# A change to a kernel

A Trainium2 kernel in raw Bass. Each change is traced through the code before it is run; then its result is given, and at the end why.

## The inputs

From the reference program:

~~~python
kernel_name = 'mk_perceiver_d1_seqx_r2_0635d6'
~~~

The reference program's inputs, by name, type and shape:

~~~text
x: float32 [32, 32, 1024]
ctx_512: float32 [32, 257, 256]
L0_xattn_Wq: float32 [1024, 1024]
L0_xattn_Wkv_expand: float32 [2048, 256]
L0_xattn_Wout: float32 [1024, 1024]
L0_attn_nu_log: float32 [128]
L0_attn_theta_log: float32 [128]
L0_attn_B_re: float32 [128, 1024]
L0_attn_B_im: float32 [128, 1024]
L0_attn_C_re: float32 [1024, 128]
L0_attn_C_im: float32 [1024, 128]
L0_attn_D: float32 [1024]
L0_ffn_in_gamma: float32 [1024]
L0_ffn_in_beta: float32 [1024]
L0_ffn_agg_w: float32 [1024, 1024]
L0_ffn_agg_b: float32 [1024]
L0_ffn_pn_gamma: float32 [1024]
L0_ffn_pn_beta: float32 [1024]
L0_ffn_d1_w: float32 [1024, 4096]
L0_ffn_d1_b: float32 [4096]
L0_ffn_d2_w: float32 [4096, 1024]
L0_ffn_d2_b: float32 [1024]
L0_ffn_bc_w: float32 [1024, 1024]
L0_ffn_bc_b: float32 [1024]
L0_ffn_gate_w: float32 [1024, 1024]
L0_ffn_gate_b: float32 [1024]
L0_ffn_out_gamma: float32 [1024]
L0_ffn_out_beta: float32 [1024]
~~~

## The kernel

This version passes the check below. Parts that the changes do not touch are left out, as marked.

~~~python
from contextlib import ExitStack
import concourse.bass as bass
from concourse import mybir
F32 = mybir.dt.float32
I32 = mybir.dt.int32
ALU = mybir.AluOpType
ACT = mybir.ActivationFunctionType
AX = mybir.AxisListType
P = 128
BANK = 512
TWO_PI = 6.283185307179586
MASKED = -1.0e38
# ... lines 13 to 16 left out
        self.sem, self.n, self.term = sem, 0, 0
# ... lines 18 to 26 left out
def build(nc, x, xT, ctxT_d, wkT_d, wvT_d, wqT_d, woT_d, bT_d, cT_d, nu_log, theta_log, Dskip,
          in_gamma, in_beta, agg_w, agg_b, pn_gamma, pn_beta, d1_w, d1_b, d2_w, d2_b,
          bc_w, bc_b, gate_w, gate_b, out_gamma, out_beta, out):
    NB, SQ, D = x.shape
# ... lines 31 to 33 left out
    KD, KL = D // P, L // P
# ... lines 35 to 42 left out
    STEPS = 4
    assert SQ == 32 and P == NST and L == 2 * P and W4 == 256 and H4 == 2 * BANK and TG * P == BANK
    x_t = x.rearrange("b s d -> (b s) d").rearrange("(g p) d -> g p d", p=P)
    out_t = out.rearrange("b s d -> (b s) d").rearrange("(g p) d -> g p d", p=P)
    with ExitStack() as ctx:
        mem = ctx.enter_context(nc.sbuf_tensor("mem", [P, 53200], F32))
        ps = ctx.enter_context(nc.psum_tensor("ps", [P, 8 * BANK], F32))
        top = [0]
        def take(cols, at=None):
            lo = top[0] if at is None else at
            if at is None:
                top[0] += cols
            assert lo + cols <= 53200, lo + cols
            return mem[:, lo:lo + cols]
        def shaped(ap, **dims):
            return ap.rearrange("p (" + " ".join(dims) + ") -> p " + " ".join(dims), **dims)
        SLOT = 2 * D
        R_WQ = 0
        R_WKV = KD * D
        R_O = R_WKV + KL * 2 * D
        R_WO = R_O + G * D
        R_BC = R_WO + KD * D
        R_T = R_BC + 4 * D
        wqT = shaped(take(KD * D, R_WQ), q=4, k=KD, n=2 * P)
        wkT = shaped(take(2 * D, R_WKV), h=4, k=KL, n=2 * P)
        wvT = shaped(take(2 * D, R_WKV + 2 * D), k=KL, n=D)
        x_all = shaped(take(G * D, R_O), g=G, d=D)
        oT = shaped(take(G * D, R_O), g=G, k=KD, t=P)
        xcT = [shaped(take(KD * BANK, R_WO + g * KD * BANK), k=KD, t=BANK) for g in range(2)]
        woT = shaped(take(KD * D, R_WO), k=KD, n=D)
        ctxT = [shaped(take(KL * BANK, R_BC + 2 * D + g * KL * BANK), k=KL, t=BANK) for g in range(2)]
        bT = shaped(take(2 * D, R_BC), c=2, k=KD, n=NST)
        cT = shaped(take(2 * D, R_BC + 2 * D), c=2, n=D)
        gw = shaped(take(KD * D, R_WQ), k=KD, n=D)
        kT = shaped(take(4 * D, R_T), c=KD, t=BANK)
        v = shaped(take(4 * D, R_T + 4 * D), t=TG, n=D)
        R_U = R_T + 8 * D
        top[0] = R_U
        qT = shaped(take(4 * D), c=KD, t=BANK)
        soft = [shaped(take(HEADS * SQ), h=HEADS, k=SQ) for _ in range(2)]
        probsT = shaped(take(HEADS * P), h=HEADS, q=P)
        QUAD, TOK = KD // 2, 2 * P
        sum_at = [[R_BC + i * BANK for i in range(3)],
                  [R_O + 4 * D + i * BANK for i in range(3)],
                  [R_O + 4 * D + (3 + i) * BANK for i in range(3)],
                  [R_O + 7 * D, R_O + 7 * D + BANK, R_BC + 3 * BANK]]
        wq_sum = [[shaped(take(BANK, at), k=QUAD, n=P) for at in row] for row in sum_at]
        lo, hi = slice(0, QUAD), slice(QUAD, KD)
        early, late = slice(0, TOK), slice(TOK, BANK)
        x_sum = [[shaped(take(D, R_U + (4 + i) * D), k=QUAD, t=TOK) for i in range(3)],
                 [xcT[0][:, lo, early], xcT[0][:, lo, late], xcT[0][:, hi, early]]]
        x_in = take(D, R_U)
        xd = take(D, R_U + D)
        x2 = take(D, R_U + 2 * D)
        xd_last = take(D, R_U + 3 * D)
        x1 = take(D, R_U + 4 * D)
        x1n = take(D, R_U + 5 * D)
        x1nT = shaped(take(D, R_U + 6 * D), k=KD, t=P)
        top[0] = R_U + 7 * D
        R_STATE = top[0]
        state = [shaped(take(2 * BT * 48), c=2, b=BT, t=48) for _ in range(2)]
        stmp = shaped(take(2 * P), c=2, b=BT, t=SQ)
        R_H = top[0]
        hT = shaped(take(2 * P), c=2, b=BT, t=SQ)
        R_SKIP = top[0]
        dskip = take(D)
        diag = shaped(take(BANK, R_SKIP), t=TG, n=P)
        q_first, q_u2, q_u3 = take(TOK, R_H - TOK), take(TOK, R_H), take(TOK, R_SKIP + BANK)
        soft.append(shaped(take(HEADS * SQ, R_STATE), h=HEADS, k=SQ))
        zst = take(D, R_U)
        zT = shaped(take(D, R_U + D), k=KD, t=P)
        hid = take(H4, R_T + D)
        hidT = shaped(take(H4, R_T + D), c=H4 // P, m=P)
        th = take(W4, R_U + 4 * D)
        thb = take(W4, R_U + 4 * D + W4)
        tn = take(W4, R_U + 4 * D + 2 * W4)
# ... lines 119 to 125 stand in the diff
        h_last = shaped(take(2 * NB, R_T + D + BANK + W4 + 2 * SQ), c=2, b=NB)
        last_sum = shaped(take(4 * BT, R_T + D + BANK + W4 + 2 * SQ + 2 * NB), w=2, c=2, b=BT)
        row_pick = take(2 * NB - BT, R_T + D + BANK + W4 + 2 * SQ + 2 * NB + 4 * BT)
        d1_bias = take(H4, R_SKIP)
        spread = shaped(take(G * P, R_U), g=G, t=P)
        back = shaped(take(G * 2 * D, R_O), t=G, w=2 * D)
        x_back, gate_back = back[:, :, 0:D], back[:, :, D:2 * D]
        t_junk = take(D, R_WQ)
        t_c = [take(D, R_WQ + (1 + i) * D) for i in range(2)]
        t_gamma = take(D, R_BC)
        t_beta = take(D, R_BC + D)
        R_SPENT = top[0]
        packed = {n: take(W4) for n in ("in_g", "in_b", "agg_b", "bare", "pn_g", "pn_b", "d2_b")}
        packed["bc_b"] = take(W4, R_SKIP)
        ident = take(P)
        same_row = take(P)
        R_EARLY = top[0]
        ones = take(P)
        causal = take(SQ)
        mx, rs, ri = (take(HEADS) for _ in range(3))
        mv8 = shaped(take(2 * G), g=G, c=2)
        veps8, rs8, power8 = (take(G) for _ in range(3))
        top[0] = R_EARLY + W4
        group_mask = take(NJ)
        small = take(160)
        mvz = shaped(take(2 * G), g=G, c=2)
# ... lines 152 to 166 stand in the diff
        s6 = shaped(small[:, 0:12], a=2, c=6)
        mv = small[:, 12:14]
        veps = small[:, 14:15]
        rstd = small[:, 15:16]
        power = small[:, 16:17]
        ssm = small[:, 65:85]
        apow = shaped(small[:, 85:100], l=5, c=3)
        gam = small[:, 100:101]
        s6x = shaped(small[:, 17:29], a=2, c=6)
        mvx = small[:, 29:31]
        s6f = small[:, 101:107]
        s24 = shaped(small[:, 107:131], j=NJ, c=6)
        ssmk = small[:, 131:133]
        powers8 = small[:, 133:141]
        half = small[:, 141:142]
        scratch = small[:, 142:143]
        vz = small[:, 144:152]
        t_sum = [small[:, 152 + e:153 + e] for e in range(2)]
        t_nm = [small[:, 154 + e:155 + e] for e in range(2)]
        t_ssd = [small[:, 156 + e:157 + e] for e in range(2)]
        t_rs = [small[:, 158 + e:159 + e] for e in range(2)]
        x2_d = nc.dram_tensor("x2_spill", [G, P, D], F32, kind="Internal").ap()
        gate_d = nc.dram_tensor("gate_spill", [G, P, D], F32, kind="Internal").ap()
        def bank(i, cols=BANK):
            return ps[:, i * BANK:i * BANK + cols]
        TA, TB = bank(0), bank(1)
        def sem(name):
            return ctx.enter_context(nc.semaphore(name))
        const_ready = sem("const_ready")
        warm_ready = sem("warm_ready")
        ssm_in = sem("ssm_in")
        gam_ready = sem("gam_ready")
        ssm_pool = sem("ssm_pool")
        ssm_act = sem("ssm_act")
        ssm_arg = sem("ssm_arg")
        dve_chain = sem("dve_chain")
        pool_chain = sem("pool_chain")
        ctx_in = [sem(f"ctx_in{g}") for g in range(2)]
        wk_in = [sem(f"wk_in{h}") for h in range(4)]
        wv_in = sem("wv_in")
        xs_in = [sem(f"xs_in{g}") for g in range(2)]
        xT_in = [sem(f"xT_in{g}") for g in range(2)]
        wq_in = [sem(f"wq_in{q}") for q in range(4)]
        wo_in = sem("wo_in")
        b_in, c_in = sem("b_in"), sem("c_in")
        c_negated = sem("c_negated")
        state_zero = sem("state_zero")
        mean_diag, mean_full, xc_ready = sem("mean_diag"), sem("mean_full"), sem("xc_ready")
        v8_ready, rs_ready = sem("v8_ready"), sem("rs_ready")
        proj_full, proj_evac = sem("proj_full"), sem("proj_evac")
        wq_sums, x_sums = sem("wq_sums"), sem("x_sums")
        q_full, q_read = sem("q_full"), sem("q_read")
        first_copied = sem("first_copied")
        probs_zero = sem("probs_zero")
        x_loaded = sem("x_loaded")
        dskip_loaded = sem("dskip_loaded")
        a_full, a_free = sem("a_full"), sem("a_free")
        b_full, b_free = sem("b_full"), sem("b_free")
        var_ready = sem("var_ready")
        rstd_ready = sem("rstd_ready")
        o_full, o_evac = sem("o_full"), sem("o_evac")
        s_full, s_read = sem("s_full"), sem("s_read")
        shifted_ready = sem("shifted_ready")
        exp_ready = sem("exp_ready")
        pT_ready = sem("pT_ready")
        y_full, y_read = sem("y_full"), sem("y_read")
        x1n_ready = sem("x1n_ready")
        xd_ready = sem("xd_ready")
        bu_full, bu_evac = sem("bu_full"), sem("bu_evac")
        h_ready = sem("h_ready")
        c_full, c_read = sem("c_full"), sem("c_read")
        par_loaded = sem("par_loaded")
        gbias_loaded, dbias_loaded = sem("gbias_loaded"), sem("dbias_loaded")
        gw_loaded, bcb_loaded = sem("gw_loaded"), sem("bcb_loaded")
# ... lines 241 to 247 stand in the diff
        z_ready = sem("z_ready")
        hsum_ready, hid_ready = sem("hsum_ready"), sem("hid_ready")
# ... lines 250 to 256 stand in the diff
        gate_stored = sem("gate_stored")
        gate_in, x2_in = ([sem(f"{name}{i}") for i in range(G)] for name in ("gate_in", "x2_in"))
        gamma_ready = sem("gamma_ready")
        bc_ready = sem("bc_ready")
        tail_in = sem("tail_in")
        bb_full, bb_read = sem("bb_full"), sem("bb_read")
        sum_ready, nm_ready, ssd_ready, rs_done, c_ready = (sem(n) for n in ("sum_ready", "nm_ready", "ssd_ready", "rs_done", "c_ready"))
        xb_full = sem("xb_full")
        fin_ready = sem("fin_ready")
        xd_half, bzero = sem("xd_half"), sem("bzero")
        zshift_ready = sem("zshift_ready")
        passed_dve, passed_pe = sem("passed_dve"), sem("passed_pe")
        out_done = sem("out_done")
        block = ctx.enter_context(nc.Block())
        K0, V0, K1, V1, PROJ = 0, KD, 2 * KD, 3 * KD, 4 * KD
        NP = KD // 2
        P1, P6, P7, P5, P2, P4, P3 = range(1, 8)
        U2, U3, C22, U4, C11, C21, C12 = range(1, 8)
        Q_END = 7 * 2 * NP
        def q_bank(p, product):
            return bank((1, 2, 3, 0)[(7 * p + product - P1) % 4], TOK)
        def score_bank(t, e):
# ... lines 279 to 286 stand in the diff
        FIRST = [8, 42, 66, 96, 123]
        GAPS = [(2, 0, 1)] + [(2, 2, 1)] * (STEPS - 1)
        HID_A, HID_B = 11, 18
        def gates_after(step, q):
            first = FIRST[step] + sum(GAPS[step])
            return first + (q + 1) * (FIRST[step + 1] - first) // PIECES
        def half_done(step, q):
            u = gates_after(step, q)
# ... lines 295 to 301 stand in the diff
            return shaped(slot, j=NJ, n=BANK) if q < D1P else shaped(slot, j=2, n=D)
        @block.sync
        def _(sp):
            sp.dma_start(ctxT[0], ctxT_d[0]).then_inc(ctx_in[0], 16)
            sp.dma_start(x_all[:, 0:TG, :], x_t[0:TG].rearrange("g p d -> p g d")).then_inc(xs_in[0], 16)
            sp.dma_start(wvT, wvT_d).then_inc(wv_in, 16)
            sp.dma_start(xcT[0], xT[0]).then_inc(xT_in[0], 16)
            for q in range(2):
                sp.dma_start(wqT[:, q], wqT_d[q]).then_inc(wq_in[q], 16)
            sp.dma_start(x_all[:, TG:G, :], x_t[TG:G].rearrange("g p d -> p g d")).then_inc(xs_in[1], 16)
            for q in range(2, 4):
                sp.dma_start(wqT[:, q], wqT_d[q]).then_inc(wq_in[q], 16)
            sp.dma_start(xcT[1], xT[1]).then_inc(xT_in[1], 16)
            sp.dma_start(ctxT[1], ctxT_d[1]).then_inc(ctx_in[1], 16)
            for name, w in (("in_g", in_gamma), ("in_b", in_beta), ("agg_b", agg_b), ("pn_g", pn_gamma),
                            ("pn_b", pn_beta), ("d2_b", d2_b)):
                for j in range(NJ):
                    sp.dma_start(packed[name][32 * j:32 * j + 32, :],
                                 w[None, j * W4:(j + 1) * W4].broadcast_to([32, W4])).then_inc(par_loaded, 16)
            sp.wait_ge(q_full, Q_END)
            sp.dma_start(woT, woT_d).then_inc(wo_in, 16)
            sp.dma_start(bT, bT_d).then_inc(b_in, 16)
            sp.wait_ge(q_read, Q_END)
            sp.dma_start(dskip, Dskip[None, :].broadcast_to([P, D])).then_inc(dskip_loaded, 16)
            sp.wait_ge(proj_full, PROJ)
            sp.dma_start(cT, cT_d).then_inc(c_in, 16)
            def load_resident(r, signal):
                sp.dma_start(as_piece(resident[r], RESIDENT_Q[r]), piece_source(RESIDENT_Q[r])).then_inc(signal, 16)
            sp.wait_ge(s_full, G)
            sp.dma_start(x_in, x_t[0, :, :]).then_inc(x_loaded, 16)
            sp.dma_start(gate_bias, gate_b[None, :].broadcast_to([P, D])).then_inc(gbias_loaded, 16)
            sp.dma_start(shaped(ring[0], j=2, n=D), agg_w[0]).then_inc(slot_in[0], 16)
            def store_x2(g):
                sp.wait_ge(c_read, 2 * g + 3)
                sp.dma_start(x2_d[g, :, :], x2).then_inc(x2_stored, 16)
            def next_x(g):
                sp.wait_ge(y_read, 2 * g)
# ... lines 339 to 360 stand in the diff
            for j in range(NJ):
# ... lines 362 to 368 stand in the diff
                for i, part in enumerate(parted):
# ... lines 370 to 376 stand in the diff
                    sp.dma_start(as_piece(ring[m % RING], q), piece_source(q)).then_inc(slot_in[m % RING], 16)
                    m += 1
# ... lines 379 to 405 stand in the diff
                if t < G - 1:
                    sp.wait_ge(gate_stored, 16 * (2 * t + 3))
                    sp.dma_start(gate_back[:, t, :], gate_d[t, :, :]).then_inc(gate_in[t], 16)
                sp.dma_start(x_back[:, t, :], x2_d[t, :, :]).then_inc(x2_in[t], 16)
            for t in range(2):
                bring_back(t)
            sp.wait_ge(slot_used, used_to(STEPS - 1, PIECES - 1))
            for t in range(2, 4):
                bring_back(t)
            sp.wait_ge(bc_full, 1)
            for t in range(4, G):
                bring_back(t)
            for t in range(G):
                sp.wait_ge(fin_ready, 2 * t + 2)
                sp.dma_start(out_t[t, :, :], x_back[:, t, :]).then_inc(out_done, 16)
            sp.wait_ge(out_done, 16 * G)
        @block.gpsimd
        def _(pool):
            chain = Count(pool_chain)
            def then(instruction):
                pool.wait_ge(pool_chain, chain.one(instruction))
            def ones_where_zero(ap, base, pattern, fill=1.0):
                return nc.gpsimd.affine_select(out=ap, in_=ap, compare_op=ALU.not_equal, fill=fill, base=base,
                                               pattern=pattern, channel_multiplier=1)
            then(nc.gpsimd.memset(ident, 0.0))
            then(ones_where_zero(ident, 0, [[-1, P]]))
            then(nc.gpsimd.memset(power8, -0.5))
            nc.gpsimd.memset(ones, 1.0).then_inc(const_ready, 1)
            quad = shaped(probsT[:, 0, :], j=BT, k=SQ)
            then(nc.gpsimd.memset(quad, 0.0))
            then(nc.gpsimd.affine_select(out=quad, in_=quad, compare_op=ALU.is_ge, fill=MASKED, base=0,
                                         pattern=[[-SQ, BT], [-1, SQ]], channel_multiplier=1))
            for j in range(BT):
                then(nc.gpsimd.tensor_copy(causal[32 * j:32 * j + 32, :], quad[32 * j:32 * j + 32, j, :]))
            then(nc.gpsimd.memset(power, -0.5))
            then(nc.gpsimd.memset(powers8, -0.5))
            then(nc.gpsimd.memset(half, 0.5))
            nc.gpsimd.memset(group_mask, 0.0).then_inc(const_ready, 1)
            def power_of(dst, src, exponent):
                return nc.gpsimd.tensor_tensor(dst, src, exponent, ALU.pow)
            for g in range(2):
                tiles = slice(g * TG, (g + 1) * TG)
                pool.wait_ge(v8_ready, g + 1)
                power_of(rs8[:, tiles], veps8[:, tiles], power8[:, tiles]).then_inc(rs_ready, 1)
            pool.wait_ge(const_ready, 2)
            for j in range(NJ):
                then(nc.gpsimd.memset(group_mask[32 * j:32 * j + 32, j:j + 1], 1.0))
            then(nc.gpsimd.memset(same_row, 0.0))
            for m in range(1 - NJ, NJ - 1):
                then(ones_where_zero(same_row, 32 * m, [[-1, P]]))
            ones_where_zero(same_row, 32 * (NJ - 1), [[-1, P]]).then_inc(const_ready, 1)
            pool.wait_ge(q_full, 7 * NP)
            nc.gpsimd.memset(probsT, 0.0).then_inc(probs_zero, 1)
            pool.wait_ge(ssm_pool, 1)
            power_of(gam, ssm[:, 12:13], half).then_inc(gam_ready, 1)
            def residual(g, xd=xd):
                pool.wait_ge(var_ready, g + 1)
                power_of(rstd, veps, power).then_inc(rstd_ready, 1)
                if xd is not xd_last and g:
                    pool.wait_ge(c_read, 2 * g + 1)
                if g == 0:
                    pool.wait_ge(dskip_loaded, 16)
                pool.wait_ge(x1n_ready, g + 1)
                nc.gpsimd.tensor_tensor(xd, x1n, dskip, ALU.mult).then_inc(xd_half, 1)
                pool.wait_ge(xd_half, g + 1)
                nc.gpsimd.tensor_tensor(xd, xd, x1, ALU.add).then_inc(xd_ready, 1)
            pool.wait_ge(s_full, G)
            then(nc.gpsimd.memset(h_last, 0.0))
            then(nc.gpsimd.memset(th_old, 0.0))
            then(nc.gpsimd.memset(row_pick, 0.0))
            ones_where_zero(row_pick[:, NB - BT:NB], 1 - SQ, [[-SQ, BT]]).then_inc(pick_ready, 1)
            pool.wait_ge(pT_ready, G)
            for u in state:
                nc.gpsimd.memset(u, 0.0).then_inc(state_zero, 1)
# ... lines 480 to 491 left out
            for step in range(1, STEPS):
                deviation(G + 2 + step)
            pool.wait_ge(b_full, 2 * G + STEPS)
# ... lines 495 to 499 left out
            pool.wait_ge(slot_used, used_to(STEPS - 1, PIECES - 1))
# ... lines 501 to 508 left out
        def _(act):
# ... lines 510 to 653 left out
            for step in range(STEPS):
# ... lines 655 to 679 left out
        def _(dve):
# ... lines 681 to 998 left out
                then(nc.vector.bn_aggr(mvx, s6x))
                chain.one(nc.vector.tensor_copy(mvz[:, g, :], mvx))
            def add_states(g, first):
                dve.wait_ge(xd_ready, g + 1)
                if not first:
                    dve.wait_ge(x2_stored, 16 * g)
                for n in range(2):
                    add_half(g, n, xd, 4)
                state_stats(g)
            def z_variances(lo, hi):
                dve.wait_ge(dve_chain, chain.n)
                ts(vz[:, lo:hi], mvz[:, lo:hi, 1], LN_EPS, None, ALU.add).then_inc(zv_ready, 1)
            def z_shifts(lo, hi, n):
                dve.wait_ge(zr_ready, n)
                then(tt(zshift[:, lo:hi], mvz[:, lo:hi, 0], zscale[:, lo:hi], ALU.mult))
                ts(zshift[:, lo:hi], zshift[:, lo:hi], -1.0, None, ALU.mult).then_inc(zshift_ready, 1)
            shifted(4)
            weights(4)
            turned_weights(4)
            shifted(5)
            shifted(6)
            weights(5)
            turned_weights(5)
            weights(6)
            turned_weights(6)
            shifted(7)
            weights(7)
            turned_weights(7)
            residual(0, 0)
            residual(0, 1)
            dve.sem_inc(c_read, 1)
            dve.wait_ge(o_full, 2 * G)
            norm(x1n, x1, 0).then_inc(x1n_ready, 1)
            dve.wait_ge(c_in, 16)
            nc.vector.tensor_scalar_mul(cT[:, 1, :], cT[:, 1, :], -1.0).then_inc(c_negated, 1)
            for g in range(1, G):
                bank_b(x1nT[:, 4:8, :])
                dve.wait_ge(xd_ready, g)
                residual(g, 0)
                recurrence(g - 1)
                residual(g, 1)
                if g < G - 1:
                    add_states(g - 1, g == 1)
                if g == 2:
                    last_weights()
                if g == OLD:
                    z_variances(0, OLD)
            z_shifts(0, OLD, 1)
            bank_b(x1nT[:, 4:8, :])
            add_states(G - 2, False)
            dve.sem_inc(g_read, 2)
            dve.sem_inc(gate_stored, 16)
            B.n += 1
            last_state()
            level(0)
            st_n = Count(st_in)
            def row_stats(src, factor, eps):
                then(nc.vector.bn_stats(s6f, src))
                st_n.one(tt(s24, s6f[:, None, :].broadcast_to([P, NJ, 6]),
                            group_mask[:, :, None].broadcast_to([P, NJ, 6]), ALU.mult))
                dve.wait_ge(st_full, st_n.n)
                settled()
                then(nc.vector.bn_aggr(mv, bank(7)[:, 0:24]))
                ts(veps, mv[:, 1:2], factor, eps, ALU.mult, ALU.add).then_inc(var_ready, 1)
            def row_norm(src, gamma, beta, n):
                then(stt(tn, src, mv[:, 0:1], gamma, ALU.subtract, ALU.mult))
                dve.wait_ge(rstd_ready, n + 1)
                stt(tn, tn, rstd, beta, ALU.mult, ALU.add).then_inc(tn_ready, 1)
            dve.wait_ge(par_loaded, 16 * 6 * NJ)
            dve.wait_ge(old_loaded, 16 * NJ)
            dve.wait_ge(const_ready, 3)
            dve.wait_ge(cl_full, 1)
            then(tt(th, bank(6)[:, 0:W4], th_old, ALU.add))
            row_stats(th, 1.0 + FFN_EPS, LN_EPS * FFN_EPS)
# ... lines 1073 to 1079 stand in the diff
                to = gate_out if t < G - 1 else gate_back[:, t, h]
                dve.wait_ge(g_full, 2 * t + n + 1)
                if t < G - 1:
                    dve.wait_ge(gate_stored, 16 * (2 * t + n + 1))
                tt(to, bank(4 + n), gate_bias[:, h], ALU.add).then_inc(g_read, 1)
            def hidden_sum(step, i):
                h = slice(i * BANK, (i + 1) * BANK)
                dve.wait_ge(slot_used, used_to(step, (i + 1) * KD - 1))
                tt(hid[:, h], bank(2 + i), d1_bias[:, h], ALU.add).then_inc(hsum_ready, 1)
            def half_gate(step, q):
                t, n = half_done(step, q)
                gate_sum(t, n)
                if n and t + 1 < G:
                    bank_b(zT[:, 4:8, :])
            dve.wait_ge(gbias_loaded, 16)
            dve.wait_ge(dbias_loaded, 16 * NJ)
            for step in range(STEPS):
                row_stats(th, 1.0, FFN_EPS)
                row_norm(th, packed["pn_g"], packed["pn_b"], step + G + 1)
                if step == 0:
                    dve.wait_ge(x2_stored, 16 * (G - 1))
                    for n in range(2):
                        add_half(G - 1, n, xd_last, 2)
                    gate_sum(0, 0)
                then(tt(thb, th, packed["d2_b"], ALU.add))
                if step == 0:
                    state_stats(G - 1)
                    z_variances(OLD, G)
                for q in range(PIECES):
                    if q == KD:
                        hidden_sum(step, 0)
                    if q == 2 * KD:
                        hidden_sum(step, 1)
                        if step == 0:
                            z_shifts(OLD, G, 2)
                    if q == HID_B:
                        bank_b(hidT[:, 4:8, :])
                    if half_done(step, q):
                        half_gate(step, q)
                dve.wait_ge(slot_used, used_to(step, PIECES - 1))
                then(tt(th, bank(6)[:, 0:W4], thb, ALU.add))
            nc.vector.tensor_copy(tn, th).then_inc(tn_ready, 1)
            dve.wait_ge(bc_full, 1)
            dve.wait_ge(bzero, 1)
            dve.wait_ge(bcb_loaded, 16 * NJ)
            for j in range(NJ):
                r = slice(32 * j, 32 * j + 32)
                last = tt(bcast[r, j, :], bank(6)[r, 0:W4], packed["bc_b"][r, :], ALU.add)
            last.then_inc(bc_ready, 1)
            gate_sum(G - 1, 1)
            def gated(t, n):
                h = slice(n * BANK, (n + 1) * BANK)
                if n == 0:
                    dve.wait_ge(gate_in[t], 16) if t < G - 1 else dve.wait_ge(tanh_ready, 2 * G - 1)
                dve.wait_ge(bb_full, 2 * t + n + 1)
                stt(gate_back[:, t, h], gate_back[:, t, h], 1.0, bank(2 + 2 * (t % 2) + n), ALU.add, ALU.mult)\
                    .then_inc(bb_read, 1)
            def summed(t):
                dve.wait_ge(x2_in[t], 16)
                dve.wait_ge(bb_read, 2 * t + 2)
                if t >= 2:
                    dve.wait_ge(nm_ready, t - 1)
                stt(gate_back[:, t, :], x_back[:, t, :], zscale[:, t:t + 1], gate_back[:, t, :], ALU.mult, ALU.add,
                    accum_out=t_sum[t % 2]).then_inc(sum_ready, 1)
            def minus_mean(t):
                dve.wait_ge(sum_ready, t + 1)
                if t >= 2:
                    dve.wait_ge(ssd_ready, t - 1)
                    dve.wait_ge(c_ready, t - 1)
                ts(t_nm[t % 2], t_sum[t % 2], -1.0 / D, None, ALU.mult).then_inc(nm_ready, 1)
            def centred(t):
                dve.wait_ge(nm_ready, t + 1)
                if t >= 2:
                    dve.wait_ge(fin_ready, 2 * t - 2)
# ... lines 1154 to 1179 left out
        def _(pe):
# ... lines 1181 to 1459 left out
                project(g, 1)
                outputs(g - 1, False)
            transpose_x1n(G - 1)
            inputs(G - 1)
            pe.wait_ge(const_ready, 3)
            used = Count(slot_used)
            turned = {}
            gate_next = [0]
            def z_transposes(t):
                pe.wait_ge(z_ready, t + 1)
                bank_a(*cols(zst, 0, 1, 2, 3))
                bank_b(*cols(zst, 4, 5, 6, 7))
                turned[t] = (A.n, B.n)
            def gates(count):
                for _ in range(count):
                    t, u = divmod(gate_next[0], 2 * KD)
                    n, k = divmod(u, KD)
                    gate_next[0] += 1
                    if u == 0:
                        pe.wait_ge(a_free, turned[t][0])
                        pe.wait_ge(b_free, turned[t][1])
                    if k == 0:
                        pe.wait_ge(g_read, 2 * t + n + 1)
                    for j in range(NJ):
                        r = slice(32 * j, 32 * j + 32)
                        last = nc.tensor.matmul(bank(4 + n)[r, :], zT[:, k, r], gw[:, k, n * BANK:(n + 1) * BANK],
                                                start=(k == 0), stop=(k == KD - 1))
                    if k == KD - 1:
                        last.then_inc(g_full, 1)
                    if u == 2 * KD - 1 and t + 1 < G:
                        z_transposes(t + 1)
            def stats(n):
                pe.wait_ge(st_in, n)
                nc.tensor.matmul(bank(7)[:, 0:24], same_row, small[:, 107:131], start=True, stop=True)\
                    .then_inc(st_full, 1)
            def transposed_thought(n):
                pe.wait_ge(tn_ready, n)
                bank_a(*cols(tn, 0, 1))
                return A.n
            def streamed(m):
                pe.wait_ge(slot_in[m % RING], 16 * (m // RING + 1))
            def rows_product(n, chunks):
                for c in range(2):
                    k = 2 * n + c
                    for j in range(NJ):
                        last = nc.tensor.matmul(bank(6)[32 * j:32 * j + 32, 0:W4],
                                                tT[:, k % 2, 32 * (k // 2):32 * (k // 2) + 32],
                                                chunks[:, c, j * W4:(j + 1) * W4],
                                                start=(k == 0), stop=(k == KD - 1))
                return last
            def last_tokens():
                def rows(j):
                    return bank(6)[32 * j:32 * j + 32, 0:W4]
                pe.wait_ge(pick_ready, 1)
                pe.wait_ge(bu_evac, G + 1)
                pe.wait_ge(c_read, 2 * G - 1)
                pe.wait_ge(xd_ready, G)
                for j in range(NJ):
                    nc.tensor.matmul(rows(j), row_pick[:, BT:BT + NB], x2[:, j * W4:(j + 1) * W4], start=True, stop=False)
                for j in range(NJ):
                    nc.tensor.matmul(rows(j), row_pick[:, 0:NB], xd_last[:, j * W4:(j + 1) * W4], start=False, stop=False)
                pe.wait_ge(hl_ready, 2)
                for c in range(2):
                    for j in range(NJ):
                        last = nc.tensor.matmul(rows(j), h_last[:, c, :], cT[:, c, j * W4:(j + 1) * W4],
                                                start=False, stop=(c == 1))
                last.then_inc(cl_full, 1)
            pe.wait_ge(gw_loaded, 16)
            z_transposes(0)
            gates(2)
            last_tokens()
            gates(2)
            stats(1)
            gates(3)
# ... lines 1534 to 1552 stand in the diff
                if step == 0:
                    outputs(G - 1, True, 2)
                gates(GAPS[step][1])
                turned_thought = transposed_thought(step + 2)
                gates(GAPS[step][2])
                pe.wait_ge(a_free, turned_thought)
                for q in range(PIECES):
                    if q == HID_A:
                        pe.wait_ge(hid_ready, 2 * step + 1)
                        bank_a(*cols(hid, 0, 1, 2, 3))
                        first_half = A.n
                    if q == HID_B:
                        pe.wait_ge(hid_ready, 2 * step + 2)
                        bank_b(*cols(hid, 4, 5, 6, 7))
                        second_half = B.n
                    if q in RESIDENT_Q:
                        if step == 0 and q in arrival:
                            pe.wait_ge(*arrival[q])
                        piece = None if q == PARTED_Q else as_piece(resident[RESIDENT_Q.index(q)], q)
                    else:
                        streamed(m)
                        piece = as_piece(ring[m % RING], q)
                        m += 1
                    if q < D1P:
                        i, k = divmod(q, KD)
                        if step == 0 and k == 0:
                            pe.wait_ge(c_read, 2 * G + i)
                        for j in range(NJ):
                            last = nc.tensor.matmul(bank(2 + i)[32 * j:32 * j + 32, :],
                                                    tT[:, k % 2, 32 * (k // 2):32 * (k // 2) + 32],
                                                    piece[:, j, :], start=(k == 0), stop=(k == KD - 1))
                    else:
                        c, jp = divmod(q - D1P, 2)
                        if c == 0 and jp == 0:
                            pe.wait_ge(a_free, first_half)
                        if c == H4 // P // 2 and jp == 0:
                            pe.wait_ge(b_free, second_half)
                        for jj in range(2):
                            j = 2 * jp + jj
                            for n in range(NJ):
                                last = nc.tensor.matmul(bank(6)[32 * n:32 * n + 32, 0:W4],
                                                        hidT[:, c, 32 * j:32 * j + 32],
                                                        parted_cols(jj * D + n * W4) if q == PARTED_Q
                                                        else piece[:, jj, n * W4:(n + 1) * W4],
                                                        start=(c == 0 and j == 0), stop=(q == PIECES - 1 and jj == 1))
                    if q not in RESIDENT_Q:
                        used.one(last)
                    gates(gates_after(step, q) - gates_after(step, q - 1))
            gates(2)
            turned_thought = transposed_thought(STEPS + 2)
            gates(1)
            pe.wait_ge(a_free, turned_thought)
            for n in range(AGG):
                pe.wait_ge(bc_in[n], 16)
                last = rows_product(n, shaped(bc_slot[n], j=2, n=D))
            last.then_inc(bc_full, 1)
            gates(2)
            pe.wait_ge(bc_ready, 1)
            pe.wait_ge(b_free, B.n)
            def broadcast(t):
                for n in range(2):
                    if t >= 2:
                        pe.wait_ge(bb_read, 2 * t - 3 + n)
                    nc.tensor.matmul(bank(2 + 2 * (t % 2) + n), spread[:, t, :],
                                     bcast.rearrange("p j n -> p (j n)")[:, n * BANK:(n + 1) * BANK],
                                     start=True, stop=True).then_inc(bb_full, 1)
            def skipped(t):
                pe.wait_ge(x2_in[t], 16)
                for n in range(2):
                    h = slice(n * BANK, (n + 1) * BANK)
                    if t >= 2:
                        pe.wait_ge(fin_ready, 2 * t - 3 + n)
                    to = bank((0, 6)[t % 2] + n)
                    nc.tensor.matmul(to, ident, x_back[:, t, h], start=True, stop=False)
                    nc.tensor.matmul(to, ident, t_beta[:, h], start=False, stop=True).then_inc(xb_full, 1)
# ... lines 1628 to 1679 left out
~~~

## The check

Each version is built for the chip and then run in the instruction-level simulator with its race detector on. The run must end, and the outputs must be finite and agree with the reference within bounds. A version can fail by a data race, a semaphore race, a deadlock, NaN or inf, wrong values, a read of memory that it has not written, or a refusal by the build. The simulator fills memory that was never written with NaN and refuses most reads of bytes that still belong to an earlier tile. The race detector takes semaphore waits and drains, with what follows from them, as order. Queue order serves between TensorE's matmuls and transposes, except in the row-tile case below; on another engine it does not order a compute instruction's write after an earlier compute instruction's read, whatever the distance. It also counts as data races, when nothing orders them, two engines on one PSUM bank and 32-partition quadrant, reads included; two matmuls from different row tiles of one tiling mode into one bank and quadrant; and two Pool instructions in which different Q7 cores both read or both write the same 16 partitions, the cores being counted from each operand's start partition. A wait on an engine's compute instruction covers its earlier compute instructions. Most reads of SBUF or PSUM bytes last written under another tensor's name are refused, padding included.

## Change 1, to the kernel above

~~~diff
--- before.py
+++ after.py
@@ -119,7 +119,6 @@
         bcast = shaped(take(D, R_U + 5 * D), j=NJ, n=W4)
         gate_out = take(BANK, R_U + 5 * D)
         gate_bias = take(D, R_T)
-        agg_last = shaped(take(SLOT, R_WO + 3 * SLOT), j=2, n=D)
         last_product = shaped(take(BANK, R_T + D), w=2, m=2 * BT, t=SQ)
         th_old = take(W4, R_T + D + BANK)
         last_weight = shaped(take(2 * SQ, R_T + D + BANK + W4), w=2, t=SQ)
@@ -152,15 +151,16 @@
         zscale = take(G)
         zshift = take(G)
         tT = shaped(take(2 * P), c=2, m=P)
-        ring = [take(SLOT, R_T + (1 + i) * SLOT) for i in range(3)]
-        resident = [take(SLOT, R_WKV + i * SLOT) for i in range(2)] + [take(SLOT, R_O + i * SLOT) for i in range(4)] \
+        ring = [take(SLOT, R_T + (1 + i) * SLOT) for i in range(3)] + [take(SLOT, R_WKV + SLOT)]
+        resident = [take(SLOT, R_WKV)] + [take(SLOT, R_O + i * SLOT) for i in range(4)] \
             + [take(SLOT, R_WO + i * SLOT) for i in range(4)] \
             + [take(SLOT, R_BC), take(SLOT, R_U + 6 * D), take(SLOT, R_BC + SLOT), take(SLOT, R_U + 2 * D)]
         parted = [take(D, R_SPENT), take(BANK, R_U + 5 * D + BANK), take(W4, R_U + 4 * D + 3 * W4), take(W4, R_EARLY)]
         parted_at = [0, D, D + BANK, D + BANK + W4, SLOT]
-        bc_slot = resident[0:2] + resident[6:8]
+        bc_slot = resident[0:4]
         RING, RES = len(ring), len(resident) + 1
         assert R_STATE + 2 * 2 * BT * 48 + 2 * P == R_U + 8 * D
+        LATE = 9
         D1P = 2 * KD
         D2P = HID // P // 2
         PIECES = D1P + D2P
@@ -241,7 +241,7 @@
         slot_in = [sem(f"slot_in{i}") for i in range(RING)]
         slot_used = sem("slot_used")
         res_wkv, res_o, res_wo = sem("res_wkv"), sem("res_o"), sem("res_wo")
-        res_one = {r: sem(f"res_one{r}") for r in range(9, RES)}
+        res_one = {r: sem(f"res_one{r}") for r in range(LATE, RES)}
         zv_ready, zr_ready = sem("zv_ready"), sem("zr_ready")
         st_in, st_full = sem("st_in"), sem("st_full")
         tn_ready = sem("tn_ready")
@@ -250,7 +250,6 @@
         g_full, g_read = sem("g_full"), sem("g_read")
         tanh_ready = sem("tanh_ready")
         x2_stored = sem("x2_stored")
-        agg_loaded, agg_full = sem("agg_loaded"), sem("agg_full")
         old_loaded, zx_loaded = sem("old_loaded"), sem("zx_loaded")
         pick_ready, hl_ready, cl_full = sem("pick_ready"), sem("hl_ready"), sem("cl_full")
         bc_in, bc_full = [sem(f"bc_in{i}") for i in range(4)], sem("bc_full")
@@ -279,8 +278,9 @@
             if t < TG:
                 return bank(4 + 2 * (t // 2) + e)[:, t % 2 * TOK:(t % 2 + 1) * TOK]
             return bank((4 if t == TG + 1 else 6) + e, TOK)
-        RESIDENT_Q = [2, 4, 5, 8, 9, 12, 14, 16, 18, 20, 22, 24, 27, 29, 30]
+        RESIDENT_Q = [2, 4, 5, 8, 9, 12, 14, 16, 18, 20, 22, 24, 27, 30]
         PARTED_Q = RESIDENT_Q[-1]
+        BC_AT = [11, 17, 21, 26]
         STREAMED_Q = [q for q in range(PIECES) if q not in RESIDENT_Q]
         AGG = KD // 2
         OLD = G - 2
@@ -295,7 +295,7 @@
             return divmod(u // KD - 1, 2) if u % KD == 0 and u != gates_after(step, q - 1) else None
         def used_to(step, q):
             assert q in STREAMED_Q
-            return AGG - 1 + step * len(STREAMED_Q) + STREAMED_Q.index(q) + 1
+            return AGG + step * len(STREAMED_Q) + STREAMED_Q.index(q) + 1
         def piece_source(q):
             return d1_w[q] if q < D1P else d2_w[q - D1P]
         def as_piece(slot, q):
@@ -339,22 +339,20 @@
                 sp.dma_start(x_in, x_t[g, :, :]).then_inc(x_loaded, 16)
             next_x(1)
             sp.wait_ge(o_full, 2 * G)
-            for m in (1, 2):
+            for m in range(1, AGG):
                 sp.dma_start(shaped(ring[m], j=2, n=D), agg_w[m]).then_inc(slot_in[m], 16)
             sp.dma_start(gw, gate_w).then_inc(gw_loaded, 16)
-            for r in range(2):
-                load_resident(r, res_wkv)
+            load_resident(0, res_wkv)
             for i in range(1, G // 2):
                 next_x(2 * i)
                 store_x2(2 * i - 2)
                 next_x(2 * i + 1)
                 store_x2(2 * i - 1)
                 sp.wait_ge(y_full, 4 * i)
-                load_resident(1 + i, res_o)
+                load_resident(i, res_o)
             sp.wait_ge(y_full, 2 * G)
-            sp.dma_start(agg_last, agg_w[AGG - 1]).then_inc(agg_loaded, 16)
-            load_resident(5, res_o)
-            for r in (6, 7, 8):
+            load_resident(4, res_o)
+            for r in range(5, LATE):
                 load_resident(r, res_wo)
             store_x2(G - 2)
             sp.wait_ge(xd_ready, G)
@@ -362,7 +360,7 @@
                 sp.dma_start(d1_bias[32 * j:32 * j + 32, :],
                              d1_b[None, j * H4:(j + 1) * H4].broadcast_to([32, H4])).then_inc(dbias_loaded, 16)
             sp.wait_ge(bu_full, G)
-            load_resident(10, res_one[10])
+            load_resident(9, res_one[9])
             def load_parted():
                 sp.wait_ge(st_in, 2)
                 flat = piece_source(PARTED_Q).rearrange("p j n -> p (j n)")
@@ -370,7 +368,7 @@
                     sp.dma_start(part, flat[:, parted_at[i]:parted_at[i + 1]]).then_inc(res_one[RES - 1], 16)
             def load_bc(n):
                 sp.dma_start(shaped(bc_slot[n], j=2, n=D), bc_w[n]).then_inc(bc_in[n], 16)
-            m = AGG - 1
+            m = AGG
             for step in range(STEPS):
                 for q in STREAMED_Q:
                     sp.wait_ge(slot_used, m - RING + 1)
@@ -379,27 +377,24 @@
                     if step == 0 and q == 7:
                         sp.wait_ge(c_full, 2 * G)
                         store_x2(G - 1)
-                        load_resident(9, res_one[9])
                     if step == 0 and q == 11:
                         sp.wait_ge(h_ready, G)
+                        load_resident(10, res_one[10])
+                    if step == 0 and q == 15:
                         load_resident(11, res_one[11])
-                    if step == 0 and q == 15:
-                        load_resident(12, res_one[12])
                     if step == 0 and q == 19:
                         sp.wait_ge(x2_stored, 16 * G)
                         sp.wait_ge(zv_ready, 2)
-                        load_resident(13, res_one[13])
+                        load_resident(12, res_one[12])
                     if step == 0 and q == 23:
                         load_parted()
-                    if step == STEPS - 1 and q == 10:
-                        load_bc(0)
+                    if step == STEPS - 1 and q in BC_AT:
+                        load_bc(BC_AT.index(q))
                     if step == STEPS - 1 and q == 25:
                         sp.wait_ge(hsum_ready, 2 * STEPS)
                         for j in range(NJ):
                             sp.dma_start(packed["bc_b"][32 * j:32 * j + 32, :],
                                          bc_b[None, j * W4:(j + 1) * W4].broadcast_to([32, W4])).then_inc(bcb_loaded, 16)
-            for n in range(1, AGG):
-                load_bc(n)
             sp.dma_start(t_gamma, out_gamma[None, :].broadcast_to([P, D])).then_inc(tail_in, 16)
             sp.dma_start(t_beta, out_beta[None, :].broadcast_to([P, D])).then_inc(tail_in, 16)
             def bring_back(t):
@@ -1073,7 +1068,7 @@
             row_norm(th, packed["in_g"], packed["in_b"], G)
             for l in range(1, 5):
                 level(l)
-            dve.wait_ge(agg_full, 1)
+            dve.wait_ge(slot_used, AGG)
             then(tt(th, bank(6)[:, 0:W4], packed["agg_b"], ALU.add))
             def gate_sum(t, n):
                 h = slice(n * BANK, (n + 1) * BANK)
@@ -1534,19 +1529,17 @@
             turned_thought = transposed_thought(1)
             gates(1)
             pe.wait_ge(a_free, turned_thought)
-            for n in range(AGG - 1):
+            for n in range(AGG):
                 streamed(n)
                 used.one(rows_product(n, shaped(ring[n], j=2, n=D)))
-            pe.wait_ge(agg_loaded, 16)
-            rows_product(AGG - 1, agg_last).then_inc(agg_full, 1)
-            arrival = {RESIDENT_Q[0]: (res_wkv, 32), RESIDENT_Q[2]: (res_o, 64), RESIDENT_Q[6]: (res_wo, 48)}
-            for r in range(9, RES):
+            arrival = {RESIDENT_Q[0]: (res_wkv, 16), RESIDENT_Q[1]: (res_o, 64), RESIDENT_Q[5]: (res_wo, 64)}
+            for r in range(LATE, RES):
                 arrival[RESIDENT_Q[r]] = (res_one[r], 16)
             arrival[PARTED_Q] = (res_one[RES - 1], 16 * len(parted))
             def parted_cols(lo):
                 i = max(i for i in range(len(parted)) if parted_at[i] <= lo)
                 return parted[i][:, lo - parted_at[i]:lo - parted_at[i] + W4]
-            m = AGG - 1
+            m = AGG
             for step in range(STEPS):
                 gates(GAPS[step][0])
                 stats(step + 2)
~~~

### Trace

1. The hunks, in the diff's order.
 - `agg_last` is removed (at `R_WO + 3 * SLOT`).
 - `ring` gains a fourth slot at `R_WKV + SLOT`; `resident` loses that slot; `bc_slot` becomes `resident[0:4]`; `LATE = 9` is new.
 - `res_one` is keyed from `LATE`.
 - The semaphores `agg_loaded` and `agg_full` are removed.
 - `RESIDENT_Q` drops 29 (14 entries); `BC_AT` is new.
 - `used_to` counts from `AGG` instead of `AGG - 1`.
 - The sync queue loads three agg pieces into `ring[1..3]` and renumbers the resident loads.
 - The streaming loop starts at `m = AGG`; the late resident loads shift by one; all four bc loads move into the last step at `BC_AT`.
 - DVE waits `slot_used >= AGG`.
 - PE runs four agg products from the ring; the `arrival` thresholds change.

2. Addresses, in columns. The assert fixes `W4 == 256`, `H4 == 2 * BANK`, `L == 2 * P`. The slices (`D` split into two banks, `NJ * W4`) give D = 1024, KD = 8, KL = 2, NJ = 4, AGG = 4; the two groups of TG = 4 give G = 8. Then R_WKV = 8D, R_O = 12D, R_WO = 20D, R_BC = 28D, R_T = 32D, R_U = 40D, SLOT = 2D.
 - Ring: 34D, 36D, 38D, 10D.
 - Resident: 0 at 8D; 1 to 4 at 12D, 14D, 16D, 18D; 5 to 8 at 20D, 22D, 24D, 26D; then 28D, 46D, 30D, 42D; 13 is the parted one. RES = 14, matching the length of `RESIDENT_Q`.
 - No `take` without an address is added, so space does not grow.

3. Is `ring[3]` at 10D free when agg piece 3 arrives? Those columns held `wvT`. The sync queue passed `sp.wait_ge(proj_full, PROJ)` with PROJ = 4·KD, which covers K0, V0, K1 and V1, before `sp.dma_start(shaped(ring[m], j=2, n=D), agg_w[m])`. The V projections have read it; closed by that wait.

4. Do the ring counts agree?
 - STREAMED_Q is 0, 1, 3, 6, 7, 10, 11, 13, 15, 17, 19, 21, 23, 25, 26, 28, 29, 31: 18 entries.
 - First streamed load: m = 4, `slot_used >= 1`, ring[0], whose agg product was the first `used.one`. Step 1, q = 0: m = 22, wait 19, slot 2; piece 18 is its last user and is the nineteenth count. Last: m = 75, wait 72, slot 3; piece 71 is the seventy-second.
 - PE waits `16 * (m // RING + 1)`: m = 3 needs 16 and m = 7 needs 32 on slot_in[3], one load each.
 - `used_to(3, 31)` = 4 + 54 + 18 = 76, the total of increments. 7, 15 and 31 are all streamed, so its assert holds. The counts close.

5. Do the resident loads reach their thresholds?
 - res_wkv: one load, 16. res_o: r = 1, 2, 3 in the loop plus 4, so 64. res_wo: `range(5, 9)`, so 64.
 - res_one[9] (28D) after `bu_full, G`, used at q = 20; res_one[10] (46D) at sync q = 11 for q = 22; res_one[11] (30D) at 15 for 24; res_one[12] (42D) at 19 for 27; parted at 23 for 30.
 - Sync at q = 23 of step 0 needs only `slot_used >= 13`, reached by PE long before q = 30. No cycle appears.
 - Resident 8 at 26D overwrites `woT`, after `sp.wait_ge(y_full, 2 * G)`. Closed.

6. Is DVE's new agg wait complete? `dve.wait_ge(slot_used, AGG)` needs four; the fourth increment sits on the last matmul of `rows_product(3, ...)`, and it covers earlier PE instructions. The bank 6 read is ordered. Closed.

7. Are the bc loads placed after the last read of their slots? Their slots are 8D, 12D, 14D, 16D, holding q = 2, 4, 5, 8.
 - q = 11 of step 3: m = 64, wait 61, so streamed entry 2 (q = 3) is done, and q = 2 with it.
 - q = 17: m = 67, wait 64, entry 5 (q = 10) done, covering q = 4. The loads at 21 and 26 come later still, covering q = 5 and 8.
 The loads themselves are safe against the earlier readers.

8. Who else uses 12D to 18D late? `back = shaped(take(G * 2 * D, R_O), t=G, w=2 * D)`: tile t lies at 12D + 2D·t, with `x_back` in the first D and `gate_back` in the second. So bc_slot[1] is back[0], bc_slot[2] is back[1], bc_slot[3] is back[2]. Formerly the bc slots were 8D, 10D, 20D, 22D, the last two being back[4] and back[5]. Those are brought back only after `sp.wait_ge(bc_full, 1)`.

9. Does any wait hold `bring_back(0)` until the bc products have read 12D? The unchanged text is `for t in range(2): bring_back(t)`, placed before both the `slot_used` wait and the `bc_full` wait.
 - Inside, tile 0 waits only `gate_stored >= 48`, met early by the gate stores, then issues `sp.dma_start(gate_back[:, 0, :], ...)` and `sp.dma_start(x_back[:, 0, :], x2_d[0, :, :])`.
 - The strongest earlier PE wait on the queue is `slot_used >= 72` at m = 75, which is entry 13 of step 3, q = 25. PE's bc reads come after q = 31: `pe.wait_ge(bc_in[n], 16)`, then `rows_product(n, shaped(bc_slot[n], j=2, n=D))`.
 - Nothing orders the write to 12D..14D against PE's read of bc_slot[1] there. The same holds for tile 1 and bc_slot[2].

10. Are the two DMA writes into 12D ordered? `load_bc(1)` increments bc_in[1], which the printed sync code never waits on before `bring_back(0)`. The Trainium skill's DMA page states that two DMAs on one queue are not ordered in their writes, and only the completion semaphore orders them. So the sync queue makes no wait of its own on `bc_in[1]` for this write after write.

11. Tile 2: `bring_back(2)` follows `slot_used >= 76`, the last streamed product. PE's bc products still lie after that, so bc_slot[3] at 16D is overwritten unordered as well. Tiles 4 and up wait for `bc_full`, but the bc slots are no longer there.

12. Weighing. The ring, the counters and the resident loads close. The fault is that `bc_slot = resident[0:4]` puts three bc pieces onto `back[0..2]`, which the sync queue refills without waiting for `bc_full`. It holds on every schedule, since no chain of waits runs from the bc products to those DMAs. Wrong values would follow, since tile data replaces bc weights, but the race is met at the access itself. The forecast is a data race in SBUF.

Verdict before the run: it fails with a data race (chance of passing: 3 in 100).

### Result

The version failed with a data race.

~~~text
RaceCondition: Single-core race (core 0)
READ(mem) without proper synchronization with prior op WRITE(mem) that updates x2_in0 to 16, but this READ only waited on x2_in0 >= 0. The prior op is SDMA packets on HWDGE queue of SP (qSPDynamicHW) engines 0,1,2,3,4,5,6,7,8,9,10,11,12,13,14,15 (#165 on engine 0).
Prior Instruction I-322 :  SP DMACopy out=[dt.float32@mem_set+12288:[[53200, 128], [1, 1024]]] in=[dt.float32@x2_spill_set:[[1024, 128], [1, 1024]]] queue=qSPDynamicHW mode=Copy oob_is_err=True cce_op=AluOpType.bypass single_packet=False ant_dge_precooked=True  update:S[x2_in0]+=16
Current Instruction I-5807 :  PE Matmult wait:S[bc_in1]>=16 out=[dt.float32@ps_set+3072:[[4096, 32], [1, 256]]] in=[dt.float32@mem_set+12288:[[53200, 128], [1, 256]], dt.float32@mem_set+52964:[[53200, 128], [1, 32]]] start_tensor_calc=False stop_tensor_calc=False tile_size=(128, 32) tile_position=(0, 0) 
~~~

## Trying a fix

Steps 8 to 11 of the trace found it. Column 12288 is 12·D, bc_slot[1] and back[0]; I-322, updating x2_in0, is bring_back(0), and I-5807 waits only bc_in1. The repair needs slots refilled only after bc_full, 8D and 20D to 24D, with loads behind their readers q = 12, 14, 16.

~~~diff
--- before.py
+++ after.py
@@ -158,5 +158,5 @@
         parted = [take(D, R_SPENT), take(BANK, R_U + 5 * D + BANK), take(W4, R_U + 4 * D + 3 * W4), take(W4, R_EARLY)]
         parted_at = [0, D, D + BANK, D + BANK + W4, SLOT]
-        bc_slot = resident[0:4]
+        bc_slot = resident[0:1] + resident[5:8]
         RING, RES = len(ring), len(resident) + 1
         assert R_STATE + 2 * 2 * BT * 48 + 2 * P == R_U + 8 * D
@@ -281,5 +281,5 @@
         RESIDENT_Q = [2, 4, 5, 8, 9, 12, 14, 16, 18, 20, 22, 24, 27, 30]
         PARTED_Q = RESIDENT_Q[-1]
-        BC_AT = [11, 17, 21, 26]
+        BC_AT = [11, 21, 23, 26]
         STREAMED_Q = [q for q in range(PIECES) if q not in RESIDENT_Q]
         AGG = KD // 2
~~~

The slots at 20D, 22D and 24D are back[4] to back[6], refilled only after bc_full; 8D lies outside back. At q = 21, 23 and 26 the queue has passed slot_used 66, 67 and 69, so streamed q = 13, 15 and 19 are done, and with them the readers q = 12, 14 and 16. Four loads remain and no space is added. What is left is a fault in unprinted lines that this race hid. Chance of passing: 90 in 100.

The patched version passed the check.

The passing run confirms that the `x2_in0` race is gone and that no further fault shows in the simulator; the patched version was not run on a chip. The patch cures the fault. It keeps the fourth ring slot and all four bc loads in the last step, and gives up only issue points: the second load moves from q = 17 to 21 and the third from 21 to 23. Neither hunk was tested alone. The cause's "slots refilled only after bc_full" does not fit 8D, which `back` never refills.

## Why change 1 failed

The deciding rule is from the message and the code: a refill of a slot issued by another engine than the slot's last reader needs a wait that covers that reader. Before the change, `sp.wait_ge(bc_full, 1)` stood between the bc products and the refills of the two bc slots inside `back`.

Values can go wrong on a chip too: the Trainium skill's DMA page states that DMA engines do not wait on semaphores and that any wait is made by the issuing sequencer before dispatch.

The trace in hindsight. The forecast was right. Step 9 decided it, after step 8 found the overlap with `back`.

Step 1 is false in that all four bc loads move into the last step: `load_bc(0)` already stood there, at q = 10, so only the other three move into it, and that one shifts to q = 11.

Step 5 is false in "needs only `slot_used >= 13`": `load_parted` also has `sp.wait_ge(st_in, 2)`, and the q = 19 branch waits for `zv_ready` >= 2 and `x2_stored` >= 16 * G. The no-cycle conclusion is supported by the patched version, which keeps those waits and passed.

Step 9, for tile 1, and step 11 name further unordered accesses. The message reports neither, and the patched version has neither, since `bc_full` now precedes the refills of the bc slots inside `back`. That version also supports the ring and `slot_used` counts in the simulator.

To carry over. When a buffer list is re-sliced, map each new slot against every other view of the same columns, and check that the unchanged refills of those views wait for the new last reader. When a slot moves, also recheck the point at which its load is issued.
